# A change to a kernel

A Trainium2 kernel in Tile for eight cores. Each change is traced through the code before it is run; then its result is given, and at the end why.

## The inputs

From the reference program:

~~~python
kernel_name = 'mk_flamingo_gated_d1_seqx_r2_026acd'
~~~

The reference program's inputs, by name, type and shape, before any split over the cores:

~~~text
x: bfloat16 [2, 1024, 2048]
ctx_4096: bfloat16 [2, 2048, 2048]
g_xattn: bfloat16 [1]
g_ffn: bfloat16 [1]
L0_xattn_x1_scale: bfloat16 [1]
L0_xattn_x1_zp: bfloat16 [1]
L0_xattn_x2_scale: bfloat16 [1]
L0_xattn_x2_zp: bfloat16 [1]
L0_ffn_U: bfloat16 [2048, 512]
L0_ffn_S: bfloat16 [512]
L0_ffn_V: bfloat16 [2048, 512]
~~~

## The kernel

This version passes the check below.

~~~python
import concourse.bass as bass
import concourse.tile as tile
from concourse import mybir
from concourse.libnrt import get_dma_mask_from_physical, logical_to_physical_core_id
from concourse.masks import make_identity
F32 = mybir.dt.float32
BF16 = mybir.dt.bfloat16
F16 = mybir.dt.float16
ALU = mybir.AluOpType
ACT = mybir.ActivationFunctionType
POOL = mybir.EngineType.Pool
P = 128
D = 2048
TOK = 512
NT = TOK // P
KT = D // P
C = 1024
NB = C // 512
CK = C // P
R = 512
RK = R // P
OFF = 1024.0
EPS = 1e-5
GROUPS = [list(range(8))]
def input_shard_spec():
    return {
        "x": ("core_a", "core_b", None),
        "ctx_4096": ("core_a", None, "hbm"),
        "L0_ffn_U": ("hbm", None),
        "L0_ffn_V": ("hbm", None),
    }
def kernel(tc, ins, outs):
    nc = tc.nc
    x, ctx = ins["x"], ins["ctx_4096"]
    U, S, V = ins["L0_ffn_U"], ins["L0_ffn_S"], ins["L0_ffn_V"]
    out = outs[0]
    pid_act = nc.scalar.partition_id()
    pid_sp = nc.sync.partition_id()
    half_act = nc.scalar.snap((pid_act % 2) * C)
    is0 = nc.sync.snap(pid_sp == 0)
    with (
        tc.tile_pool(name="const", bufs=1) as cp,
        tc.tile_pool(name="big", bufs=1) as bp,
        tc.tile_pool(name="stage", bufs=2) as sp,
        tc.tile_pool(name="work", bufs=2) as wp,
        tc.tile_pool(name="small", bufs=2) as mp,
        tc.tile_pool(name="pmm", bufs=4, space=bass.MemoryType.PSUM) as pmm,
        tc.tile_pool(name="ptr", bufs=2, space=bass.MemoryType.PSUM) as ptr,
        tc.tile_pool(name="ph", bufs=1, space=bass.MemoryType.PSUM) as ph,
    ):
        ident = cp.tile([P, P], F16, name="ident")
        make_identity(nc, ident[:])
        identb = cp.tile([P, P], BF16, name="identb")
        make_identity(nc, identb[:])
        ones = cp.tile([P, 1], F16, name="ones")
        nc.gpsimd.memset(ones[:], 1.0)
        onesb = cp.tile([P, 1], BF16, name="onesb")
        nc.gpsimd.memset(onesb[:], 1.0)
        scal = cp.tile([P, 6], BF16, name="scal")
        for i, nm in enumerate(["L0_xattn_x1_scale", "L0_xattn_x1_zp", "L0_xattn_x2_scale", "L0_xattn_x2_zp", "g_xattn", "g_ffn"]):
            nc.scalar.dma_start(out=scal[:, i:i + 1], in_=ins[nm][:].partition_broadcast(P))
        s32 = cp.tile([P, 6], F32, name="s32")
        nc.vector.tensor_copy(s32[:], scal[:])
        s1, z1, s2, z2 = (s32[:, i:i + 1] for i in range(4))
        th = cp.tile([P, 2], F32, name="th")
        nc.scalar.activation(th[:], s32[:, 4:6], ACT.Tanh)
        inv = cp.tile([P, 2], F32, name="inv")
        nc.vector.reciprocal(inv[:, 0:1], s1)
        nc.vector.reciprocal(inv[:, 1:2], s2)
        zo = cp.tile([P, 4], F32, name="zo")
        nc.vector.tensor_scalar(zo[:, 0:1], z1, OFF, None, op0=ALU.add)
        nc.vector.tensor_scalar(zo[:, 1:2], z2, OFF, None, op0=ALU.add)
        nc.vector.tensor_scalar(zo[:, 2:3], zo[:, 0:1], -1.0, None, op0=ALU.mult)
        coef = cp.tile([P, 2], F32, name="coef")
        nc.vector.tensor_tensor(coef[:, 0:1], s1, s2, op=ALU.mult)
        nc.vector.tensor_tensor(coef[:, 0:1], coef[:, 0:1], th[:, 0:1], op=ALU.mult)
        nc.vector.tensor_tensor(coef[:, 1:2], coef[:, 0:1], zo[:, 1:2], op=ALU.mult)
        nc.vector.tensor_scalar(coef[:, 1:2], coef[:, 1:2], -1.0, None, op0=ALU.mult)
        epst = cp.tile([P, 1], F32, name="epst")
        nc.vector.memset(epst[:], EPS)
        xt = [bp.tile([P, D], BF16, name=f"x{t}") for t in range(NT)]
        q1T = [None] * NT
        q2 = [bp.tile([P, C], F16, name=f"q2_{k}") for k in range(KT)]
        vt = bp.tile([P, CK, R], BF16, name="vt")
        uT = bp.tile([P, RK, C], BF16, name="uT")
        ut = sp.tile([P, C // P, R], BF16, name="ut", bufs=1)
        def load_x(t):
            nc.sync.dma_start(out=xt[t][:], in_=x[0, t * P:(t + 1) * P, :])
        load_x(0)
        load_x(1)
        for k in range(KT):
            c_in = sp.tile([P, C], BF16, name="c_in", bufs=4)
            nc.sync.dma_start(out=c_in[:], in_=ctx[0, k * P:(k + 1) * P, :])
            t16 = sp.tile([P, C], F16, name="t16")
            nc.vector.tensor_scalar(t16[:], c_in[:], inv[:, 1:2], zo[:, 1:2], op0=ALU.mult, op1=ALU.add)
            nc.vector.tensor_scalar(q2[k][:], t16[:], OFF, OFF + 255.0, op0=ALU.max, op1=ALU.min)
        load_x(2)
        load_x(3)
        nc.sync.dma_start(out=vt[:], in_=V.rearrange("(k p) r -> p k r", p=P))
        nc.sync.dma_start(out=ut[:], in_=U.rearrange("(k p) r -> p k r", p=P))
        sv = cp.tile([P, RK], BF16, name="sv")
        with nc.allow_non_contiguous_dma(reason="512 scalars"):
            nc.sync.dma_start(out=sv[:], in_=S.rearrange("(k p) -> p k", p=P))
        recv = bp.tile([P, NT, 7, C], BF16, name="recv")
        peer = [bp.tile([P, R // 2 + 2], F32, name=f"peer{t}") for t in range(NT)]
        cs_peer = bp.tile([P, RK], F32, name="cs_peer")
        def prep(t):
            st = mp.tile([P, 4, 6], F32, name="st")
            for j in range(4):
                nc.vector.bn_stats(st[:, j, :], xt[t][:, j * 512:(j + 1) * 512])
            mv = mp.tile([P, 2], F32, name="mv")
            nc.vector.bn_aggr(mv[:], st[:])
            rs = mp.tile([P, 3], F32, name="rs")
            nc.scalar.activation(rs[:, 0:1], mv[:, 1:2], ACT.Sqrt, bias=epst[:])
            nc.vector.reciprocal(rs[:, 1:2], rs[:, 0:1])
            nc.vector.tensor_tensor(rs[:, 1:2], rs[:, 1:2], inv[:, 0:1], op=ALU.mult)
            nc.vector.scalar_tensor_tensor(rs[:, 2:3], in0=mv[:, 0:1], scalar=rs[:, 1:2], in1=zo[:, 0:1], op0=ALU.mult, op1=ALU.subtract)
            nc.vector.tensor_scalar(rs[:, 2:3], rs[:, 2:3], -1.0, None, op0=ALU.mult)
            q = wp.tile([P, D], F16, name="q")
            nc.vector.tensor_scalar(q[:], xt[t][:], rs[:, 1:2], rs[:, 2:3], op0=ALU.mult, op1=ALU.add)
            nc.vector.tensor_scalar(q[:], q[:], OFF, OFF + 255.0, op0=ALU.max, op1=ALU.min)
            q1T[t] = wp.tile([P, KT, P], F16, name="q1T", bufs=3)
            for g in range(2):
                pt = ptr.tile([P, 8, P], F16, name="pt")
                for j in range(8):
                    k = g * 8 + j
                    nc.tensor.transpose(pt[:, j, :], q[:, k * P:(k + 1) * P], ident[:])
                nc.scalar.activation(q1T[t][:, g * 8:(g + 1) * 8, :], pt[:], ACT.Identity, bias=zo[:, 2:3])
        def mm1(t):
            pr = ph.tile([P, 1], F32, name="pr")
            for k in range(KT):
                nc.tensor.matmul(pr[:], lhsT=q1T[t][:, k, :], rhs=ones[:], start=(k == 0), stop=(k == KT - 1))
            ps = [pmm.tile([P, 512], F32, name="mm") for _ in range(NB)]
            for k in range(KT):
                for n in range(NB):
                    nc.tensor.matmul(ps[n][:], lhsT=q1T[t][:, k, :], rhs=q2[k][:, n * 512:(n + 1) * 512], start=(k == 0), stop=(k == KT - 1))
            bias = mp.tile([P, 1], F32, name="bias")
            nc.vector.tensor_tensor(bias[:], pr[:], coef[:, 1:2], op=ALU.mult)
            xb = wp.tile([P, C], F32, name="xb", bufs=1)
            nc.scalar.activation(xb[:], xt[t][:, bass.ds(half_act, C)], ACT.Identity, bias=bias[:])
            x1 = wp.tile([P, C], BF16, name="x1", bufs=3)
            sums = mp.tile([P, 4], F32, name="sums")
            for n in range(NB):
                sl = slice(n * 512, (n + 1) * 512)
                nc.vector.scalar_tensor_tensor(x1[:, sl], in0=ps[n][:], scalar=coef[:, 0:1], in1=xb[:, sl], op0=ALU.mult, op1=ALU.add, accum_out=sums[:, n:n + 1])
            return x1, sums
        def ffn1(t, x1, sums):
            pay = wp.tile([P, R // 2 + 2], F32, name="pay")
            stat = pay[:, R // 2:]
            junk = wp.tile([P, C], BF16, name="junk", bufs=1)
            nc.scalar.activation(junk[:], x1[:], ACT.Square, accum_out=sums[:, 2:3])
            nc.vector.tensor_tensor(stat[:, 0:1], sums[:, 0:1], sums[:, 1:2], op=ALU.add)
            nc.vector.tensor_copy(stat[:, 1:2], sums[:, 2:3])
            pt = ptr.tile([P, 8, P], BF16, name="pt")
            for j in range(CK):
                nc.tensor.transpose(pt[:, j, :], x1[:, j * P:(j + 1) * P], identb[:])
            x1T = wp.tile([P, CK, P], BF16, name="x1T")
            nc.scalar.copy(x1T[:], pt[:])
            hp = ph.tile([P, RK, P], F32, name="hp")
            for r in range(RK):
                for k in range(CK):
                    nc.tensor.matmul(hp[:, r, :], lhsT=vt[:, k, r * P:(r + 1) * P], rhs=x1T[:, k, :], start=(k == 0), stop=(k == CK - 1))
            nc.scalar.copy(pay[:, 0:R // 2].bitcast(BF16), hp[:].rearrange("p a b -> p (a b)"))
            return pay
        with tc.collective(
            replica_groups=GROUPS,
            shared_outs=[recv[:], cs_peer[:]] + [p_[:] for p_ in peer],
            sems=1 + 2 * NT,
        ) as cc:
            def pair(dst, src, sem):
                for arm in tc.SwitchCoreId([POOL], n=256):
                    chip = arm.logical - arm.logical % 8
                    r = arm.logical % 8
                    me, mate = (logical_to_physical_core_id(chip + i, arm.node_id_4) for i in (r, r ^ 1))
                    mask = get_dma_mask_from_physical(me, mate)
                    assert mask.bit_count() == 16
                    cc.remote_dma(dst, src, remote_sem=sem, pid=mate % 8, routing_id=arm.pa.rid, dma_engine_mask=mask)
                cc.wait_inc(sem, 16, acquire=[dst])
            def prep_uv():
                pc = ph.tile([P, RK], F32, name="pr")
                for r in range(RK):
                    for k in range(CK):
                        nc.tensor.matmul(pc[:, r:r + 1], lhsT=vt[:, k, r * P:(r + 1) * P], rhs=onesb[:], start=(k == 0), stop=(k == CK - 1))
                cs = cp.tile([P, RK], F32, name="cs")
                nc.vector.tensor_copy(cs[:], pc[:])
                pair(cs_peer[:], cs[:], cc.sems[0])
                cm = cp.tile([P, RK], F32, name="cm")
                nc.vector.tensor_tensor(cm[:], cs[:], cs_peer[:], op=ALU.add)
                cmb = cp.tile([P, RK, P], BF16, name="cmb")
                nc.vector.tensor_scalar(cmb[:], cm[:].unsqueeze(2).to_broadcast([P, RK, P]), 1.0 / D, None, op0=ALU.mult)
                pb = ph.tile([P, RK, P], F32, name="hp")
                for r in range(RK):
                    nc.tensor.matmul(pb[:, r, :], lhsT=cmb[:, r, :], rhs=identb[:], start=True, stop=True)
                cmr = cp.tile([P, R], BF16, name="cmr")
                nc.scalar.copy(cmr[:], pb[:].rearrange("p a b -> p (a b)"))
                for k in range(CK):
                    nc.vector.tensor_tensor(vt[:, k, :], vt[:, k, :], cmr[:], op=ALU.subtract)
                sg = cp.tile([P, RK], F32, name="sg")
                nc.vector.tensor_scalar(sg[:], sv[:], th[:, 1:2], None, op0=ALU.mult)
                for r in range(RK):
                    pt = ptr.tile([P, 8, P], BF16, name="pt")
                    for j in range(8):
                        nc.tensor.transpose(pt[:, j, :], ut[:, j, r * P:(r + 1) * P], identb[:])
                    nc.scalar.activation(uT[:, r, :], pt[:].rearrange("p a b -> p (a b)"), ACT.Copy, scale=sg[:, r:r + 1])
            def ffn2(t, x1, pay):
                pair(peer[t][:], pay[:], cc.sems[1 + t])
                tot = mp.tile([P, 2], F32, name="tot")
                nc.vector.tensor_tensor(tot[:], pay[:, R // 2:], peer[t][:, R // 2:], op=ALU.add)
                nc.vector.tensor_scalar(tot[:], tot[:], 1.0 / D, None, op0=ALU.mult)
                var = mp.tile([P, 3], F32, name="var")
                nc.vector.tensor_tensor(var[:, 0:1], tot[:, 0:1], tot[:, 0:1], op=ALU.mult)
                nc.vector.tensor_tensor(var[:, 0:1], tot[:, 1:2], var[:, 0:1], op=ALU.subtract)
                nc.scalar.activation(var[:, 1:2], var[:, 0:1], ACT.Sqrt, bias=epst[:])
                nc.vector.reciprocal(var[:, 2:3], var[:, 1:2])
                hs = wp.tile([P, R], BF16, name="hs")
                nc.vector.tensor_tensor(hs[:], pay[:, 0:R // 2].bitcast(BF16), peer[t][:, 0:R // 2].bitcast(BF16), op=ALU.add)
                mine = wp.tile([P, C], BF16, name="mine")
                for n in range(NB):
                    po = pmm.tile([P, 512], F32, name="mm")
                    sl = slice(n * 512, (n + 1) * 512)
                    for r in range(RK):
                        nc.tensor.matmul(po[:], lhsT=hs[:, r * P:(r + 1) * P], rhs=uT[:, r, sl], start=(r == 0), stop=(r == RK - 1))
                    nc.vector.scalar_tensor_tensor(mine[:, sl], in0=po[:], scalar=var[:, 2:3], in1=x1[:, sl], op0=ALU.mult, op1=ALU.add)
                sem = cc.sems[1 + NT + t]
                for arm in tc.SwitchCoreId([POOL], n=256):
                    chip = arm.logical - arm.logical % 8
                    r = arm.logical % 8
                    phys = [logical_to_physical_core_id(chip + i, arm.node_id_4) for i in range(8)]
                    masks = [get_dma_mask_from_physical(phys[i], phys[0]) for i in range(8)]
                    if r == 0:
                        cc.wait_inc(sem, sum(m.bit_count() for m in masks[1:]), acquire=[recv[:, t]])
                    else:
                        cc.remote_dma(recv[:, t, r - 1, :], mine[:], remote_sem=sem, pid=phys[0] % 8, routing_id=arm.pa.rid, dma_engine_mask=masks[r])
                o = out.rearrange("a (b t p) c -> t p (a b) c", b=2, p=P)[t]
                nc.sync.dma_start(out=o[:, 0, 0:C], in_=mine[:], cond=is0)
                nc.sync.dma_start(out=o[:, 0, C:2 * C], in_=recv[:, t, 0, :], cond=is0)
                nc.sync.dma_start(out=o[:, 1:4, :], in_=recv[:, t, 1:7, :].rearrange("p (q h) c -> p q (h c)", h=2), cond=is0)
            prep(0)
            prep(1)
            m = [None] * NT
            m[0] = mm1(0)
            m[1] = mm1(1)
            prep(2)
            prep(3)
            prep_uv()
            pays = {}
            for t in range(NT):
                pays[t] = ffn1(t, *m[t])
                if t + 2 < NT:
                    m[t + 2] = mm1(t + 2)
                ffn2(t, m[t][0], pays[t])
~~~

## The check

Each version is built for the chip and then run in the instruction-level simulator with its race detector on. The run must end, and the outputs must be finite and agree with the reference within bounds. A version can fail by a data race, a semaphore race, a deadlock, NaN or inf, wrong values, a read of memory that it has not written, or a refusal by the build. The simulator fills memory that was never written with NaN and refuses most reads of bytes that still belong to an earlier tile. Tile gives a tile its slot at its first write; tiles of one tag take their slots in the order in which the code first writes them, while other ready work may be reordered; a deadlock over slots is found when the kernel is built.

## Change 1, to the kernel above

~~~diff
--- before.py
+++ after.py
@@ -8,7 +8,8 @@
 F16 = mybir.dt.float16
 ALU = mybir.AluOpType
 ACT = mybir.ActivationFunctionType
-POOL = mybir.EngineType.Pool
+ENG = mybir.EngineType
+POOL = ENG.Pool
 P = 128
 D = 2048
 TOK = 512
@@ -48,204 +49,309 @@
         tc.tile_pool(name="ptr", bufs=2, space=bass.MemoryType.PSUM) as ptr,
         tc.tile_pool(name="ph", bufs=1, space=bass.MemoryType.PSUM) as ph,
     ):
-        ident = cp.tile([P, P], F16, name="ident")
-        make_identity(nc, ident[:])
-        identb = cp.tile([P, P], BF16, name="identb")
-        make_identity(nc, identb[:])
-        ones = cp.tile([P, 1], F16, name="ones")
-        nc.gpsimd.memset(ones[:], 1.0)
-        onesb = cp.tile([P, 1], BF16, name="onesb")
-        nc.gpsimd.memset(onesb[:], 1.0)
-        scal = cp.tile([P, 6], BF16, name="scal")
-        for i, nm in enumerate(["L0_xattn_x1_scale", "L0_xattn_x1_zp", "L0_xattn_x2_scale", "L0_xattn_x2_zp", "g_xattn", "g_ffn"]):
-            nc.scalar.dma_start(out=scal[:, i:i + 1], in_=ins[nm][:].partition_broadcast(P))
-        s32 = cp.tile([P, 6], F32, name="s32")
-        nc.vector.tensor_copy(s32[:], scal[:])
-        s1, z1, s2, z2 = (s32[:, i:i + 1] for i in range(4))
-        th = cp.tile([P, 2], F32, name="th")
-        nc.scalar.activation(th[:], s32[:, 4:6], ACT.Tanh)
-        inv = cp.tile([P, 2], F32, name="inv")
-        nc.vector.reciprocal(inv[:, 0:1], s1)
-        nc.vector.reciprocal(inv[:, 1:2], s2)
-        zo = cp.tile([P, 4], F32, name="zo")
-        nc.vector.tensor_scalar(zo[:, 0:1], z1, OFF, None, op0=ALU.add)
-        nc.vector.tensor_scalar(zo[:, 1:2], z2, OFF, None, op0=ALU.add)
-        nc.vector.tensor_scalar(zo[:, 2:3], zo[:, 0:1], -1.0, None, op0=ALU.mult)
-        coef = cp.tile([P, 2], F32, name="coef")
-        nc.vector.tensor_tensor(coef[:, 0:1], s1, s2, op=ALU.mult)
-        nc.vector.tensor_tensor(coef[:, 0:1], coef[:, 0:1], th[:, 0:1], op=ALU.mult)
-        nc.vector.tensor_tensor(coef[:, 1:2], coef[:, 0:1], zo[:, 1:2], op=ALU.mult)
-        nc.vector.tensor_scalar(coef[:, 1:2], coef[:, 1:2], -1.0, None, op0=ALU.mult)
-        epst = cp.tile([P, 1], F32, name="epst")
-        nc.vector.memset(epst[:], EPS)
         xt = [bp.tile([P, D], BF16, name=f"x{t}") for t in range(NT)]
         q1T = [None] * NT
         q2 = [bp.tile([P, C], F16, name=f"q2_{k}") for k in range(KT)]
         vt = bp.tile([P, CK, R], BF16, name="vt")
         uT = bp.tile([P, RK, C], BF16, name="uT")
-        ut = sp.tile([P, C // P, R], BF16, name="ut", bufs=1)
-        def load_x(t):
-            nc.sync.dma_start(out=xt[t][:], in_=x[0, t * P:(t + 1) * P, :])
-        load_x(0)
-        load_x(1)
-        for k in range(KT):
-            c_in = sp.tile([P, C], BF16, name="c_in", bufs=4)
-            nc.sync.dma_start(out=c_in[:], in_=ctx[0, k * P:(k + 1) * P, :])
-            t16 = sp.tile([P, C], F16, name="t16")
-            nc.vector.tensor_scalar(t16[:], c_in[:], inv[:, 1:2], zo[:, 1:2], op0=ALU.mult, op1=ALU.add)
-            nc.vector.tensor_scalar(q2[k][:], t16[:], OFF, OFF + 255.0, op0=ALU.max, op1=ALU.min)
-        load_x(2)
-        load_x(3)
-        nc.sync.dma_start(out=vt[:], in_=V.rearrange("(k p) r -> p k r", p=P))
-        nc.sync.dma_start(out=ut[:], in_=U.rearrange("(k p) r -> p k r", p=P))
-        sv = cp.tile([P, RK], BF16, name="sv")
-        with nc.allow_non_contiguous_dma(reason="512 scalars"):
-            nc.sync.dma_start(out=sv[:], in_=S.rearrange("(k p) -> p k", p=P))
-        recv = bp.tile([P, NT, 7, C], BF16, name="recv")
+        ut = bp.tile([P, C // P, R], BF16, name="ut")
+        recv = [bp.tile([P, 8, C], BF16, name=f"recv{t}") for t in range(NT)]
         peer = [bp.tile([P, R // 2 + 2], F32, name=f"peer{t}") for t in range(NT)]
         cs_peer = bp.tile([P, RK], F32, name="cs_peer")
-        def prep(t):
+        c_in = [None] * KT
+        scal = cp.tile([P, 6], BF16, name="scal")
+        s32 = cp.tile([P, 6], F32, name="s32")
+        th = cp.tile([P, 2], F32, name="th")
+        inv = cp.tile([P, 2], F32, name="inv")
+        zo = cp.tile([P, 4], F32, name="zo")
+        coef = cp.tile([P, 2], F32, name="coef")
+        sv = cp.tile([P, RK], BF16, name="sv")
+        ident = cp.tile([P, P], F16, name="ident")
+        identb = cp.tile([P, P], BF16, name="identb")
+        ones = cp.tile([P, 1], F16, name="ones")
+        onesb = cp.tile([P, 1], BF16, name="onesb")
+        epst = cp.tile([P, 1], F32, name="epst")
+        warm = cp.tile([P, 1], F32, name="warm")
+        s1, z1, s2, z2 = (s32[:, i:i + 1] for i in range(4))
+        def load_x(t, n):
+            w = D // n
+            for j in range(n):
+                nc.sync.dma_start(out=xt[t][:, j * w:(j + 1) * w], in_=x[0, t * P:(t + 1) * P, j * w:(j + 1) * w])
+        def load_c(k):
+            c_in[k] = sp.tile([P, C], BF16, name="c_in", bufs=5)
+            nc.sync.dma_start(out=c_in[k][:], in_=ctx[0, k * P:(k + 1) * P, :])
+        def sqdev(mv, rs):
+            nc.gpsimd.tensor_scalar(rs[:, 0:1], mv[:, 1:2], EPS, -0.5, op0=ALU.add, op1=ALU.pow)
+            nc.vector.tensor_tensor(rs[:, 1:2], rs[:, 0:1], inv[:, 0:1], op=ALU.mult)
+            nc.vector.scalar_tensor_tensor(rs[:, 2:3], in0=mv[:, 0:1], scalar=rs[:, 1:2], in1=zo[:, 0:1], op0=ALU.mult, op1=ALU.subtract)
+        def stats_dve(t):
             st = mp.tile([P, 4, 6], F32, name="st")
             for j in range(4):
                 nc.vector.bn_stats(st[:, j, :], xt[t][:, j * 512:(j + 1) * 512])
             mv = mp.tile([P, 2], F32, name="mv")
             nc.vector.bn_aggr(mv[:], st[:])
+            return mv
+        def chain(mv):
             rs = mp.tile([P, 3], F32, name="rs")
-            nc.scalar.activation(rs[:, 0:1], mv[:, 1:2], ACT.Sqrt, bias=epst[:])
-            nc.vector.reciprocal(rs[:, 1:2], rs[:, 0:1])
-            nc.vector.tensor_tensor(rs[:, 1:2], rs[:, 1:2], inv[:, 0:1], op=ALU.mult)
-            nc.vector.scalar_tensor_tensor(rs[:, 2:3], in0=mv[:, 0:1], scalar=rs[:, 1:2], in1=zo[:, 0:1], op0=ALU.mult, op1=ALU.subtract)
-            nc.vector.tensor_scalar(rs[:, 2:3], rs[:, 2:3], -1.0, None, op0=ALU.mult)
-            q = wp.tile([P, D], F16, name="q")
-            nc.vector.tensor_scalar(q[:], xt[t][:], rs[:, 1:2], rs[:, 2:3], op0=ALU.mult, op1=ALU.add)
+            sqdev(mv, rs)
+            return rs
+        def stats_act_sum(t):
+            junk = wp.tile([P, D], BF16, name="junk", bufs=1)
+            am = mp.tile([P, 4], F32, name="am")
+            nc.scalar.activation(junk[:], xt[t][:], ACT.Identity, accum_out=am[:, 2:3])
+            nc.scalar.activation(am[:, 0:1], am[:, 2:3], ACT.Copy, scale=1.0 / D)
+            nc.scalar.activation(am[:, 3:4], am[:, 2:3], ACT.Copy, scale=-1.0 / D)
+            return am
+        def stats_act_var(t, am):
+            junk = wp.tile([P, D], BF16, name="junk", bufs=1)
+            nc.scalar.activation(junk[:], xt[t][:], ACT.Square, bias=am[:, 3:4], accum_out=am[:, 2:3])
+            nc.scalar.activation(am[:, 1:2], am[:, 2:3], ACT.Copy, scale=1.0 / D)
+        def quant(k, act=False):
+            t16 = sp.tile([P, C], F16, name="t16")
+            if act:
+                nc.scalar.activation(t16[:], c_in[k][:], ACT.Identity, scale=inv[:, 1:2], bias=zo[:, 1:2])
+            else:
+                nc.vector.tensor_scalar(t16[:], c_in[k][:], inv[:, 1:2], zo[:, 1:2], op0=ALU.mult, op1=ALU.add)
+            nc.vector.tensor_scalar(q2[k][:], t16[:], OFF, OFF + 255.0, op0=ALU.max, op1=ALU.min)
+        def qchunk(t, rs, c, w):
+            n = w // P
+            q = wp.tile([P, w], F16, name="q", bufs=3)
+            nc.vector.tensor_scalar(q[:], xt[t][:, c * w:(c + 1) * w], rs[:, 1:2], rs[:, 2:3], op0=ALU.mult, op1=ALU.subtract)
             nc.vector.tensor_scalar(q[:], q[:], OFF, OFF + 255.0, op0=ALU.max, op1=ALU.min)
-            q1T[t] = wp.tile([P, KT, P], F16, name="q1T", bufs=3)
-            for g in range(2):
-                pt = ptr.tile([P, 8, P], F16, name="pt")
-                for j in range(8):
-                    k = g * 8 + j
-                    nc.tensor.transpose(pt[:, j, :], q[:, k * P:(k + 1) * P], ident[:])
-                nc.scalar.activation(q1T[t][:, g * 8:(g + 1) * 8, :], pt[:], ACT.Identity, bias=zo[:, 2:3])
-        def mm1(t):
+            if c == 0:
+                q1T[t] = wp.tile([P, KT, P], F16, name="q1T", bufs=3)
+            pt = ptr.tile([P, n, P], F16, name="pt")
+            for j in range(n):
+                nc.tensor.transpose(pt[:, j, :], q[:, j * P:(j + 1) * P], ident[:])
+            nc.scalar.activation(q1T[t][:, c * n:(c + 1) * n, :], pt[:], ACT.Identity, bias=zo[:, 2:3])
+        ps = {}
+        prs = {}
+        def mm(t, k):
+            if k == 0:
+                ps[t] = [pmm.tile([P, 512], F32, name="mm") for _ in range(NB)]
+            for n in range(NB):
+                nc.tensor.matmul(ps[t][n][:], lhsT=q1T[t][:, k, :], rhs=q2[k][:, n * 512:(n + 1) * 512], start=(k == 0), stop=(k == KT - 1))
+        def rowsum(t):
             pr = ph.tile([P, 1], F32, name="pr")
             for k in range(KT):
                 nc.tensor.matmul(pr[:], lhsT=q1T[t][:, k, :], rhs=ones[:], start=(k == 0), stop=(k == KT - 1))
-            ps = [pmm.tile([P, 512], F32, name="mm") for _ in range(NB)]
-            for k in range(KT):
-                for n in range(NB):
-                    nc.tensor.matmul(ps[n][:], lhsT=q1T[t][:, k, :], rhs=q2[k][:, n * 512:(n + 1) * 512], start=(k == 0), stop=(k == KT - 1))
             bias = mp.tile([P, 1], F32, name="bias")
             nc.vector.tensor_tensor(bias[:], pr[:], coef[:, 1:2], op=ALU.mult)
-            xb = wp.tile([P, C], F32, name="xb", bufs=1)
+            xb = wp.tile([P, C], F32, name="xb")
             nc.scalar.activation(xb[:], xt[t][:, bass.ds(half_act, C)], ACT.Identity, bias=bias[:])
-            x1 = wp.tile([P, C], BF16, name="x1", bufs=3)
-            sums = mp.tile([P, 4], F32, name="sums")
-            for n in range(NB):
-                sl = slice(n * 512, (n + 1) * 512)
-                nc.vector.scalar_tensor_tensor(x1[:, sl], in0=ps[n][:], scalar=coef[:, 0:1], in1=xb[:, sl], op0=ALU.mult, op1=ALU.add, accum_out=sums[:, n:n + 1])
-            return x1, sums
-        def ffn1(t, x1, sums):
+            prs[t] = xb
+        x1s, sums_, x1Ts, pays = {}, {}, {}, {}
+        def evac1(t, n):
+            if n == 0:
+                x1s[t] = wp.tile([P, C], BF16, name="x1", bufs=3)
+                sums_[t] = mp.tile([P, 4], F32, name="sums", bufs=3)
+            sl = slice(n * 512, (n + 1) * 512)
+            nc.vector.scalar_tensor_tensor(x1s[t][:, sl], in0=ps[t][n][:], scalar=coef[:, 0:1], in1=prs[t][:, sl], op0=ALU.mult, op1=ALU.add, accum_out=sums_[t][:, n:n + 1])
+        def tx1(t, n):
+            if n == 0:
+                x1Ts[t] = wp.tile([P, CK, P], BF16, name="x1T")
+            pt = ptr.tile([P, 4, P], BF16, name="pt")
+            for j in range(4):
+                nc.tensor.transpose(pt[:, j, :], x1s[t][:, (n * 4 + j) * P:(n * 4 + j + 1) * P], identb[:])
+            nc.scalar.copy(x1Ts[t][:, n * 4:(n + 1) * 4, :], pt[:])
+        def ffn1(t):
             pay = wp.tile([P, R // 2 + 2], F32, name="pay")
             stat = pay[:, R // 2:]
-            junk = wp.tile([P, C], BF16, name="junk", bufs=1)
-            nc.scalar.activation(junk[:], x1[:], ACT.Square, accum_out=sums[:, 2:3])
+            sums = sums_[t]
+            junk = wp.tile([P, D], BF16, name="junk", bufs=1)
+            nc.scalar.activation(junk[:, 0:C], x1s[t][:], ACT.Square, accum_out=stat[:, 1:2])
             nc.vector.tensor_tensor(stat[:, 0:1], sums[:, 0:1], sums[:, 1:2], op=ALU.add)
-            nc.vector.tensor_copy(stat[:, 1:2], sums[:, 2:3])
-            pt = ptr.tile([P, 8, P], BF16, name="pt")
-            for j in range(CK):
-                nc.tensor.transpose(pt[:, j, :], x1[:, j * P:(j + 1) * P], identb[:])
-            x1T = wp.tile([P, CK, P], BF16, name="x1T")
-            nc.scalar.copy(x1T[:], pt[:])
             hp = ph.tile([P, RK, P], F32, name="hp")
             for r in range(RK):
                 for k in range(CK):
-                    nc.tensor.matmul(hp[:, r, :], lhsT=vt[:, k, r * P:(r + 1) * P], rhs=x1T[:, k, :], start=(k == 0), stop=(k == CK - 1))
+                    nc.tensor.matmul(hp[:, r, :], lhsT=vt[:, k, r * P:(r + 1) * P], rhs=x1Ts[t][:, k, :], start=(k == 0), stop=(k == CK - 1))
             nc.scalar.copy(pay[:, 0:R // 2].bitcast(BF16), hp[:].rearrange("p a b -> p (a b)"))
-            return pay
-        with tc.collective(
-            replica_groups=GROUPS,
-            shared_outs=[recv[:], cs_peer[:]] + [p_[:] for p_ in peer],
-            sems=1 + 2 * NT,
-        ) as cc:
-            def pair(dst, src, sem):
-                for arm in tc.SwitchCoreId([POOL], n=256):
+            pays[t] = pay
+        sg = cp.tile([P, RK], F32, name="sg")
+        def utr(r):
+            pt = ptr.tile([P, 8, P], BF16, name="pt")
+            for j in range(8):
+                nc.tensor.transpose(pt[:, j, :], ut[:, j, r * P:(r + 1) * P], identb[:])
+            nc.scalar.activation(uT[:, r, :], pt[:].rearrange("p a b -> p (a b)"), ACT.Copy, scale=sg[:, r:r + 1])
+        cs = cp.tile([P, RK], F32, name="cs")
+        def vsum():
+            pc = ph.tile([P, RK], F32, name="pr")
+            for r in range(RK):
+                for k in range(CK):
+                    nc.tensor.matmul(pc[:, r:r + 1], lhsT=vt[:, k, r * P:(r + 1) * P], rhs=onesb[:], start=(k == 0), stop=(k == CK - 1))
+            nc.vector.tensor_copy(cs[:], pc[:])
+        with tc.manual_schedule(engines={ENG.PE, ENG.DVE, ENG.Activation, ENG.SP}):
+            make_identity(nc, ident[:])
+            make_identity(nc, identb[:])
+            nc.gpsimd.memset(ones[:], 1.0)
+            nc.gpsimd.memset(epst[:], EPS)
+            nc.gpsimd.memset(onesb[:], 1.0)
+            for i, nm in enumerate(["L0_xattn_x1_scale", "L0_xattn_x1_zp", "L0_xattn_x2_scale", "L0_xattn_x2_zp", "g_xattn", "g_ffn"]):
+                nc.scalar.dma_start(out=scal[:, i:i + 1], in_=ins[nm][:].partition_broadcast(P))
+            load_x(0, 2)
+            load_x(1, 1)
+            for k in range(KT):
+                load_c(k)
+            mv0 = stats_dve(0)
+            am = stats_act_sum(1)
+            nc.vector.tensor_copy(s32[:], scal[:])
+            nc.vector.reciprocal(inv[:, 0:1], s1)
+            nc.vector.tensor_scalar(zo[:, 0:1], z1, OFF, None, op0=ALU.add)
+            rs0 = chain(mv0)
+            nc.vector.tensor_scalar(zo[:, 2:3], zo[:, 0:1], -1.0, None, op0=ALU.mult)
+            qchunk(0, rs0, 0, 512)
+            nc.vector.reciprocal(inv[:, 1:2], s2)
+            nc.vector.tensor_scalar(zo[:, 1:2], z2, OFF, None, op0=ALU.add)
+            for k in range(4):
+                quant(k)
+                if k == 0:
+                    stats_act_var(1, am)
+                if k < 3:
+                    qchunk(0, rs0, k + 1, 512)
+                mm(0, k)
+            rs1 = chain(am)
+            for k in range(4, 8):
+                quant(k, act=False)
+                qchunk(1, rs1, k - 4, 512)
+                mm(0, k)
+            nc.scalar.activation(th[:], scal[:, 4:6], ACT.Tanh)
+            nc.scalar.activation(warm[:], epst[:], ACT.Sqrt)
+            nc.vector.tensor_tensor(coef[:, 0:1], s1, s2, op=ALU.mult)
+            nc.vector.tensor_tensor(coef[:, 0:1], coef[:, 0:1], th[:, 0:1], op=ALU.mult)
+            nc.vector.scalar_tensor_tensor(coef[:, 1:2], in0=coef[:, 0:1], scalar=-1.0, in1=zo[:, 1:2], op0=ALU.mult, op1=ALU.mult)
+            for k in range(8, 16):
+                quant(k, act=(k % 2 == 1))
+                mm(0, k)
+                if k == 10:
+                    rowsum(0)
+                if k == 13:
+                    rowsum(1)
+                if k < 15:
+                    mm(1, k - 8)
+            evac1(0, 0)
+            evac1(0, 1)
+            nc.sync.dma_start(out=vt[:], in_=V.rearrange("(k p) r -> p k r", p=P))
+            load_x(2, 1)
+            load_x(3, 1)
+            nc.sync.dma_start(out=ut[:], in_=U.rearrange("(k p) r -> p k r", p=P))
+            with nc.allow_non_contiguous_dma(reason="512 scalars"):
+                nc.sync.dma_start(out=sv[:], in_=S.rearrange("(k p) -> p k", p=P))
+            with tc.collective(
+                replica_groups=GROUPS,
+                shared_outs=[cs_peer[:]] + [p_[:] for p_ in recv] + [p_[:] for p_ in peer],
+                sems=1 + 3 * NT,
+            ) as cc:
+                def places(arm):
                     chip = arm.logical - arm.logical % 8
-                    r = arm.logical % 8
-                    me, mate = (logical_to_physical_core_id(chip + i, arm.node_id_4) for i in (r, r ^ 1))
-                    mask = get_dma_mask_from_physical(me, mate)
-                    assert mask.bit_count() == 16
-                    cc.remote_dma(dst, src, remote_sem=sem, pid=mate % 8, routing_id=arm.pa.rid, dma_engine_mask=mask)
-                cc.wait_inc(sem, 16, acquire=[dst])
-            def prep_uv():
-                pc = ph.tile([P, RK], F32, name="pr")
-                for r in range(RK):
+                    return arm.logical % 8, [logical_to_physical_core_id(chip + i, arm.node_id_4) for i in range(8)]
+                def pair(dst, src, sem):
+                    for arm in tc.SwitchCoreId([POOL], n=256):
+                        r, phys = places(arm)
+                        mask = get_dma_mask_from_physical(phys[r], phys[r ^ 1])
+                        assert mask.bit_count() == 16
+                        cc.remote_dma(dst, src, remote_sem=sem, pid=phys[r ^ 1] % 8, routing_id=arm.pa.rid, dma_engine_mask=mask)
+                    cc.wait_inc(sem, 16, acquire=[dst])
+                def gather(t, sl, sem):
+                    for arm in tc.SwitchCoreId([POOL], n=256):
+                        r, phys = places(arm)
+                        masks = [get_dma_mask_from_physical(phys[i], phys[0]) for i in range(8)]
+                        if r == 0:
+                            cc.wait_inc(sem, sum(m.bit_count() for m in masks[1:]), acquire=[recv[t][:, 1:, sl]])
+                        else:
+                            cc.remote_dma(recv[t][:, r, sl], recv[t][:, 0, sl], remote_sem=sem, pid=phys[0] % 8, routing_id=arm.pa.rid, dma_engine_mask=masks[r])
+                def vcentre():
+                    pair(cs_peer[:], cs[:], cc.sems[0])
+                    cm = cp.tile([P, RK], F32, name="cm")
+                    nc.vector.tensor_tensor(cm[:], cs[:], cs_peer[:], op=ALU.add)
+                    cmb = cp.tile([P, RK, P], BF16, name="cmb")
+                    nc.vector.tensor_scalar(cmb[:], cm[:].unsqueeze(2).to_broadcast([P, RK, P]), 1.0 / D, None, op0=ALU.mult)
+                    pb = ph.tile([P, RK, P], F32, name="hp")
+                    for r in range(RK):
+                        nc.tensor.matmul(pb[:, r, :], lhsT=cmb[:, r, :], rhs=identb[:], start=True, stop=True)
+                    cmr = cp.tile([P, R], BF16, name="cmr")
+                    nc.scalar.copy(cmr[:], pb[:].rearrange("p a b -> p (a b)"))
                     for k in range(CK):
-                        nc.tensor.matmul(pc[:, r:r + 1], lhsT=vt[:, k, r * P:(r + 1) * P], rhs=onesb[:], start=(k == 0), stop=(k == CK - 1))
-                cs = cp.tile([P, RK], F32, name="cs")
-                nc.vector.tensor_copy(cs[:], pc[:])
-                pair(cs_peer[:], cs[:], cc.sems[0])
-                cm = cp.tile([P, RK], F32, name="cm")
-                nc.vector.tensor_tensor(cm[:], cs[:], cs_peer[:], op=ALU.add)
-                cmb = cp.tile([P, RK, P], BF16, name="cmb")
-                nc.vector.tensor_scalar(cmb[:], cm[:].unsqueeze(2).to_broadcast([P, RK, P]), 1.0 / D, None, op0=ALU.mult)
-                pb = ph.tile([P, RK, P], F32, name="hp")
-                for r in range(RK):
-                    nc.tensor.matmul(pb[:, r, :], lhsT=cmb[:, r, :], rhs=identb[:], start=True, stop=True)
-                cmr = cp.tile([P, R], BF16, name="cmr")
-                nc.scalar.copy(cmr[:], pb[:].rearrange("p a b -> p (a b)"))
-                for k in range(CK):
-                    nc.vector.tensor_tensor(vt[:, k, :], vt[:, k, :], cmr[:], op=ALU.subtract)
-                sg = cp.tile([P, RK], F32, name="sg")
-                nc.vector.tensor_scalar(sg[:], sv[:], th[:, 1:2], None, op0=ALU.mult)
-                for r in range(RK):
-                    pt = ptr.tile([P, 8, P], BF16, name="pt")
-                    for j in range(8):
-                        nc.tensor.transpose(pt[:, j, :], ut[:, j, r * P:(r + 1) * P], identb[:])
-                    nc.scalar.activation(uT[:, r, :], pt[:].rearrange("p a b -> p (a b)"), ACT.Copy, scale=sg[:, r:r + 1])
-            def ffn2(t, x1, pay):
-                pair(peer[t][:], pay[:], cc.sems[1 + t])
-                tot = mp.tile([P, 2], F32, name="tot")
-                nc.vector.tensor_tensor(tot[:], pay[:, R // 2:], peer[t][:, R // 2:], op=ALU.add)
-                nc.vector.tensor_scalar(tot[:], tot[:], 1.0 / D, None, op0=ALU.mult)
-                var = mp.tile([P, 3], F32, name="var")
-                nc.vector.tensor_tensor(var[:, 0:1], tot[:, 0:1], tot[:, 0:1], op=ALU.mult)
-                nc.vector.tensor_tensor(var[:, 0:1], tot[:, 1:2], var[:, 0:1], op=ALU.subtract)
-                nc.scalar.activation(var[:, 1:2], var[:, 0:1], ACT.Sqrt, bias=epst[:])
-                nc.vector.reciprocal(var[:, 2:3], var[:, 1:2])
-                hs = wp.tile([P, R], BF16, name="hs")
-                nc.vector.tensor_tensor(hs[:], pay[:, 0:R // 2].bitcast(BF16), peer[t][:, 0:R // 2].bitcast(BF16), op=ALU.add)
-                mine = wp.tile([P, C], BF16, name="mine")
-                for n in range(NB):
+                        nc.vector.tensor_tensor(vt[:, k, :], vt[:, k, :], cmr[:], op=ALU.subtract)
+                hss = {}
+                def exch(t):
+                    pair(peer[t][:], pays[t][:], cc.sems[1 + t])
+                    hs = wp.tile([P, R], BF16, name="hs")
+                    nc.vector.tensor_tensor(hs[:], pays[t][:, 0:R // 2].bitcast(BF16), peer[t][:, 0:R // 2].bitcast(BF16), op=ALU.add)
+                    tot = mp.tile([P, 4], F32, name="tot")
+                    nc.vector.tensor_tensor(tot[:, 0:2], pays[t][:, R // 2:], peer[t][:, R // 2:], op=ALU.add)
+                    nc.vector.tensor_scalar(tot[:, 0:2], tot[:, 0:2], 1.0 / D, None, op0=ALU.mult)
+                    nc.vector.tensor_tensor(tot[:, 2:3], tot[:, 0:1], tot[:, 0:1], op=ALU.mult)
+                    nc.vector.tensor_tensor(tot[:, 2:3], tot[:, 1:2], tot[:, 2:3], op=ALU.subtract)
+                    nc.scalar.activation(tot[:, 2:3], tot[:, 2:3], ACT.Sqrt, bias=epst[:])
+                    nc.vector.reciprocal(tot[:, 3:4], tot[:, 2:3])
+                    hss[t] = (hs, tot[:, 3:4])
+                o = out.rearrange("a (b t p) (h n c) -> t n p (a b) h c", b=2, p=P, h=2, n=NB)
+                def ffn2(t, n):
+                    hs, rstd = hss[t]
                     po = pmm.tile([P, 512], F32, name="mm")
                     sl = slice(n * 512, (n + 1) * 512)
                     for r in range(RK):
                         nc.tensor.matmul(po[:], lhsT=hs[:, r * P:(r + 1) * P], rhs=uT[:, r, sl], start=(r == 0), stop=(r == RK - 1))
-                    nc.vector.scalar_tensor_tensor(mine[:, sl], in0=po[:], scalar=var[:, 2:3], in1=x1[:, sl], op0=ALU.mult, op1=ALU.add)
-                sem = cc.sems[1 + NT + t]
-                for arm in tc.SwitchCoreId([POOL], n=256):
-                    chip = arm.logical - arm.logical % 8
-                    r = arm.logical % 8
-                    phys = [logical_to_physical_core_id(chip + i, arm.node_id_4) for i in range(8)]
-                    masks = [get_dma_mask_from_physical(phys[i], phys[0]) for i in range(8)]
-                    if r == 0:
-                        cc.wait_inc(sem, sum(m.bit_count() for m in masks[1:]), acquire=[recv[:, t]])
-                    else:
-                        cc.remote_dma(recv[:, t, r - 1, :], mine[:], remote_sem=sem, pid=phys[0] % 8, routing_id=arm.pa.rid, dma_engine_mask=masks[r])
-                o = out.rearrange("a (b t p) c -> t p (a b) c", b=2, p=P)[t]
-                nc.sync.dma_start(out=o[:, 0, 0:C], in_=mine[:], cond=is0)
-                nc.sync.dma_start(out=o[:, 0, C:2 * C], in_=recv[:, t, 0, :], cond=is0)
-                nc.sync.dma_start(out=o[:, 1:4, :], in_=recv[:, t, 1:7, :].rearrange("p (q h) c -> p q (h c)", h=2), cond=is0)
-            prep(0)
-            prep(1)
-            m = [None] * NT
-            m[0] = mm1(0)
-            m[1] = mm1(1)
-            prep(2)
-            prep(3)
-            prep_uv()
-            pays = {}
-            for t in range(NT):
-                pays[t] = ffn1(t, *m[t])
-                if t + 2 < NT:
-                    m[t + 2] = mm1(t + 2)
-                ffn2(t, m[t][0], pays[t])
+                    nc.vector.scalar_tensor_tensor(recv[t][:, 0, sl], in0=po[:], scalar=rstd, in1=x1s[t][:, sl], op0=ALU.mult, op1=ALU.add)
+                    gather(t, sl, cc.sems[1 + NT + 2 * t + n])
+                    for h in range(2):
+                        nc.sync.dma_start(out=o[t, n, :, :, h], in_=recv[t][:, h::2, sl], cond=is0)
+                vsum()
+                for k in range(7, 12):
+                    mm(1, k)
+                vcentre()
+                mv2 = stats_dve(2)
+                rs2 = chain(mv2)
+                for k in range(12, 16):
+                    mm(1, k)
+                nc.vector.tensor_scalar(sg[:], sv[:], th[:, 1:2], None, op0=ALU.mult)
+                evac1(1, 0)
+                evac1(1, 1)
+                qchunk(2, rs2, 0, 1024)
+                qchunk(2, rs2, 1, 1024)
+                tx1(0, 0)
+                tx1(0, 1)
+                for k in range(0, 8):
+                    mm(2, k)
+                ffn1(0)
+                exch(0)
+                rowsum(2)
+                for k in range(8, 16):
+                    mm(2, k)
+                mv3 = stats_dve(3)
+                rs3 = chain(mv3)
+                utr(0)
+                utr(1)
+                tx1(1, 0)
+                tx1(1, 1)
+                ffn1(1)
+                utr(2)
+                utr(3)
+                exch(1)
+                evac1(2, 0)
+                evac1(2, 1)
+                qchunk(3, rs3, 0, 1024)
+                qchunk(3, rs3, 1, 1024)
+                ffn2(0, 0)
+                ffn2(0, 1)
+                tx1(2, 0)
+                tx1(2, 1)
+                for k in range(0, 3):
+                    mm(3, k)
+                ffn1(2)
+                exch(2)
+                rowsum(3)
+                ffn2(1, 0)
+                ffn2(1, 1)
+                for k in range(3, 16):
+                    mm(3, k)
+                evac1(3, 0)
+                evac1(3, 1)
+                ffn2(2, 0)
+                ffn2(2, 1)
+                tx1(3, 0)
+                tx1(3, 1)
+                ffn1(3)
+                exch(3)
+                ffn2(3, 0)
+                ffn2(3, 1)
~~~

### Trace

1. Hunks in order.
- `ENG` alias: a name only.
- Tile declarations move to the front. `ut` goes to `bp`, and `recv` becomes four tiles `[P, 8, C]` with slot 0 local.
- New helpers: `load_x` in pieces, `load_c` (`c_in` bufs 5), `sqdev` with a Pool `pow`, ACT statistics for tile 1, `quant` on DVE or ACT, `qchunk`.
- `mm`, `rowsum`, `evac1` and `tx1` split the former `mm1` and `ffn1`. Tags: `mm`, `pr`, `pt`, `hp`, `xb` (now 2), `sums` (3), `x1` (3).
- `manual_schedule` fixes the code order of PE, DVE, ACT and SP.
- The collective now has 13 semaphores and a per-half `gather`. Output DMAs read `recv[t][:, h::2, sl]`.

2. SBUF in bytes per partition.
- `bp`: xt 16384, q2 32768, vt, uT and ut 24576, recv 65536, peer 4 × 1056 = 4224, cs_peer 32; sum 143520.
- `const`: about 3008. `stage`: 10240 + 4096 = 14336.
- `work`: junk 4096, q 3 × 2048, q1T 12288, xb 8192, x1 6144, x1T 4096, pay 2112, hs 2048; sum 45120.
- `small`: about 608.

The total is 206592. The Trainium skill's SBUF page leaves about 208 KiB, so about 6,200 bytes remain. PSUM is 4 `mm` + 2 `pt` + `pr` + `hp` = 8 banks, exactly all.

3. Does SP stall for ever on `c_in`? `load_c(5)` needs the slot of `c_in[0]`, freed by `quant(0)`, which is later in the code but on DVE. `quant(0)` needs c_in[0], s32 (from ACT-issued DMAs) and rs0 (from x0, loaded earlier on SP). None waits for an SP instruction after load_c(5). Loads 6 to 15 follow likewise, and `vt` comes after them. No cycle.

4. Quantisation chunks. With w = 512, n = 4, `qchunk(0, rs0, 0)` fills q1T[0] columns k = 0..3; chunks 1, 2, 3 are issued at k = 0, 1, 2. `mm(0, 4)` needs chunk 1, already issued. Tile 1 has chunks 0..3 at k = 4..7, and `mm(1, 0)` comes at k = 8. The guard `if k < 15` gives mm(1, 0..6), then 7..11, then 12..15: sixteen trips, start once, stop once. Tile 2 is 0..7 and 8..15; tile 3 is 0..2 and 3..15. All groups are complete.

5. Signs. `rs[:, 2:3]` is now mean·rs1 − zo0 without the negation, and `qchunk` uses `op1=ALU.subtract`, giving (x − mean)·rs1 + zo0. This equals the old form. `coef[:, 1:2]` is coef0·(−1)·zo1, also equal.

6. ACT statistics. `accum_out=am[:, 2:3]` gives the sum; `am[:, 0:1]` is the mean and `am[:, 3:4]` its negative. Square with that bias gives (x − mean)², summed into am2 again, and `am[:, 1:2]` is the variance. Could the second accumulation add to the first? The old code's accum_out went to columns that nothing had written before in that tile, and a sum onto them would not have passed the check, so the write replaces. `chain(am)` reads only columns 0 and 1, both written.

7. Pool `pow`: (var + EPS)^(−0.5) on `[P, 1]` SBUF operands. The skill's PSUM rule against GPSIMD is not touched, since mv and rs are SBUF. rs0 column 0 is read by DVE after Pool's write through the tile dependency.

8. PSUM slots. `mm` order: ps0 (2), ps1 (2), ps2 (2, after evac1(0)), po(0,0) and po(0,1) (after evac1(1)), ps3 (after evac1(2), which precedes ffn2(0)), then po for tiles 1, 2, 3. When po(1,0) is written, ps3 holds two banks and the other two are released by the DVE reads of ffn2(0). `pr`: rowsum(0), rowsum(1), vsum, rowsum(2), rowsum(3), each followed by its DVE reader before the next. `hp`: vcentre, then ffn1(0..3), each followed by an ACT copy. Groups held open in `mm` share no bank with the transposes in between, so no `first_mm` clears another's bits.

9. Two-slot tiles. xb(2) needs xb(0), read last in evac1(0), earlier. x1(3) needs x1(0), whose last reader is ffn2(0, 1), before evac1(3). x1T(2) follows ffn1(0). pay(2) follows exch(0), whose remote DMA and DVE reads free pay(0). hs(2) and tot(2) come in exch(2), after ffn2(0); hs(3) and tot(3) come after ffn2(1). rs2 needs rs0, last used in qchunk(0, 3); rs3 needs rs1. q1T(3) needs q1T(0), last read by mm(0, 15). Each release lies earlier in code order.

10. ACT quant at odd k from 9: `scale=inv[:, 1:2], bias=zo[:, 1:2]` into F16. Values from 1024 have spacing 1, so the same integer rounding follows; the skill gives ACT one rounding for scale and bias, a difference of rare ties. Within bounds.

11. Semaphores. Indices are 0, 1..4, and 5 + 2t + n, from 5 to 12; 13 allotted. Each is waited on once, so no increments mix. A pair waits for 16, and gather waits for the mask sum of seven senders.

12. Does gather half 0 race with half 1? DVE writes `recv[t][:, 0, 512:1024]` while the remote DMA reads columns 0..511: disjoint. Remote writes land in slots r = 1..7 on core 0, disjoint from local slot 0. The output DMA for h = 0 reads slots 0, 2, 4, 6; slot 0 comes from DVE, the others from `acquire=[recv[t][:, 1:, sl]]`. h = 1 reads 1, 3, 5, 7. Other cores skip by `cond=is0`. Slot r goes to row block r // 2, half r % 2, columns h·1024 + n·512: the old mapping.

13. Cross-core order. Every core sends exch(t) before waiting for it, and non-zero cores only send in gather. The core-0 wait in gather(0, 0) depends on peers passing exch(1), to which core 0 has already sent. No cycle. vt is centred only after vsum's reads, and ffn1(0) follows.

14. Weighing: no step found a fault. The riskiest access is the output read of `recv[t][:, h::2, sl]` mixing a local and seven remote slots; it is closed by the DVE write of slot 0 and `acquire=[recv[t][:, 1:, sl]]`. The remaining doubt is the builder's treatment of `manual_schedule` around the collective and of Pool `pow`. The forecast is a pass.

Verdict before the run: it passes the check (chance of passing: 75 in 100).

### Result

The version was refused by the build.

~~~text
AssertionError: tensor_scalar on nc.gpsimd: op0=add and op1=pow must each be one of bypass, add, subtract, mult, max, min, is_equal, is_gt, is_ge, is_le, is_lt, the Pool engine's TENSOR_SCALAR op set (neuron-cc: NCC_IXCG966 "Instruction engine check failed (Pool)"; a bit-vector op pair is a Vector-engine-only form there, NCC_IBIR766). not_equal and the bit-vector ops run on nc.vector.tensor_scalar; divide, pow, mod and abs_max on neither engine's tensor_scalar
~~~

## Trying a fix

The message names `tensor_scalar` on `nc.gpsimd` with `op0=add` and `op1=pow`. The change's helper `sqdev` has the only such line, `nc.gpsimd.tensor_scalar(rs[:, 0:1], mv[:, 1:2], EPS, -0.5, op0=ALU.add, op1=ALU.pow)`. `add` is in the printed Pool set and `pow` is not, so the build stops at the first `chain(mv0)`. Step 7 checked the memory space of the operands, not the op set. Moving the line to `nc.vector` cannot help: the message puts `pow` on neither engine's `tensor_scalar`. A repair must supply 1/sqrt(var + EPS) times `inv[:, 0:1]` in `rs[:, 1:2]` by legal instructions. The kernel's former pair does so: an ACT `Sqrt` with `bias=epst[:]`, then a DVE `reciprocal`. Inside `sqdev` it serves all four tiles at once.

~~~diff
--- before.py
+++ after.py
@@ -82,6 +82,7 @@
             nc.sync.dma_start(out=c_in[k][:], in_=ctx[0, k * P:(k + 1) * P, :])
         def sqdev(mv, rs):
-            nc.gpsimd.tensor_scalar(rs[:, 0:1], mv[:, 1:2], EPS, -0.5, op0=ALU.add, op1=ALU.pow)
-            nc.vector.tensor_tensor(rs[:, 1:2], rs[:, 0:1], inv[:, 0:1], op=ALU.mult)
+            nc.scalar.activation(rs[:, 0:1], mv[:, 1:2], ACT.Sqrt, bias=epst[:])
+            nc.vector.reciprocal(rs[:, 1:2], rs[:, 0:1])
+            nc.vector.tensor_tensor(rs[:, 1:2], rs[:, 1:2], inv[:, 0:1], op=ALU.mult)
             nc.vector.scalar_tensor_tensor(rs[:, 2:3], in0=mv[:, 0:1], scalar=rs[:, 1:2], in1=zo[:, 0:1], op0=ALU.mult, op1=ALU.subtract)
         def stats_dve(t):
~~~

Both instructions stood in the passing kernel, and no other `pow` is printed. The new risk is one more ACT instruction per tile in the fixed order. Each `Sqrt` waits only for `epst` and for statistics issued earlier on DVE or ACT, so no cycle arises. No tile is added; the 206592 bytes and the 8 PSUM banks stand. A fault that the refusal hid, in the manual schedule or the collective, remains the main doubt. Chance of passing: 71 in 100.

The patched version passed the check.

The patched version passes, so the builder accepts the new instructions and the results agree; it was not run on a chip. The patch cures the fault for the check but gives up the Pool `pow`. The forecast's "Each `Sqrt` waits only for `epst` and for statistics" is false for tiles 2 and 3: with `bufs=2`, their `rs` tiles also need the slots of `rs0` and `rs1`, last read in earlier `qchunk` calls.

## Why change 1 failed

An ALU op must belong to the op set of the engine's instruction, whatever the memory, shape or dtype of its operands. The rule comes from the build message. Before the change these lines met it by using no `pow`: they took `ACT.Sqrt` with `bias=epst[:]` and then `nc.vector.reciprocal`. The Trainium skill's ScalarE page advises the same two operations for a reciprocal square root, in the other order.

On a chip. The build refuses this version, so no program exists and nothing reaches a chip.

The trace in hindsight. Step 7 went wrong. It stood on the faulty line and tested only the memory and the tile dependency. It assumed without a check that Pool's `tensor_scalar` accepts `op1=ALU.pow`. The printed code gave a warning: the passing kernel formed this value with `ACT.Sqrt` and `nc.vector.reciprocal`, `exch` in the changed version still does, and `pow` appears nowhere else. That much proves nothing, but it left the op's legality open. Step 14 even named "Pool `pow`" as a doubt and still forecast a pass.

Its other doubt, `manual_schedule` around the collective, did not come true in the patched version.

Step 13 speaks of cores waiting in `exch` and `gather`. `cc.wait_inc` in its default form only declares a count; later accesses to the buffers in `acquire=` wait for it. Its finding of no cycle is not undermined by that. The totals of step 2 recount to 206592 bytes and stand.

To carry over. When a change moves arithmetic to another engine, check each ALU op of the instruction against that engine's op set as well as the operands' memory. A `pow` in a `tensor_scalar` is refused on both `nc.gpsimd` and `nc.vector`, as this message states.
